# A change to a kernel

A Trainium2 kernel in raw Bass. Each change is traced through the code before it is run; then its result is given, and at the end why.

## The inputs

From the reference program:

~~~python
kernel_name = 'mk_xattn_ffn_d1_seqx_r8_af38a8'
~~~

The reference program's inputs, by name, type and shape:

~~~text
x: float32 [16, 256, 128]
ctx_1024: float32 [16, 1601, 128]
L0_xattn_q_w: float32 [128, 128]
L0_xattn_q_b: float32 [128]
L0_xattn_k_w: float32 [128, 128]
L0_xattn_k_b: float32 [128]
L0_xattn_v_w: float32 [128, 128]
L0_xattn_v_b: float32 [128]
L0_xattn_o_w: float32 [128, 128]
L0_xattn_o_b: float32 [128]
L0_ffn_router_w: float32 [8, 128]
L0_ffn_w1: float32 [8, 128, 512]
L0_ffn_w2: float32 [8, 512, 128]
~~~

## The kernel

This version passes the check below. Parts that the changes do not touch are left out, as marked.

~~~python
from contextlib import ExitStack
import numpy as np
import concourse.bass as bass
from concourse import mybir
F32 = mybir.dt.float32
F32R = mybir.dt.float32r
BF16 = mybir.dt.bfloat16
I32 = mybir.dt.int32
U32 = mybir.dt.uint32
ALU = mybir.AluOpType
ACT = mybir.ActivationFunctionType
AX = mybir.AxisListType.X
P = 128
BATCHES = 16
TOKENS = 256
CONTEXT = 1601
DIM = 128
HEADS = 16
HD = DIM // HEADS
BLOCK = 64
TILES = TOKENS // P
GROUPS = HEADS // 4
UNITS = GROUPS * TILES
EXPERTS = 8
HIDDEN = 512
ALL = BATCHES * TOKENS
CAPACITY = int(1.25 * ALL * 2 / EXPERTS) + 1
QUEUE = 1344
INIT_P = 64
INIT_R = QUEUE // INIT_P
USED = 1284
ROW = DIM + 2
EPS = 1e-5
MASKED = -1e30
FAR = float(1 << 20)
PARTS = 3
PAIRS = 6
FLAG_ROW = PAIRS * HD
MAX_ROWS = FLAG_ROW + 1
CONST_ROWS = P - FLAG_ROW
MASK_ROW = 64
KEY_TILE = [0, 0, 1, 2]
CHUNKS = [512, 512, USED - 1024]
FC = HIDDEN // P
IDENT, COSQ, SINQ, COSK, SINK = 0, P, P + TOKENS, P + 2 * TOKENS, P + 3 * TOKENS
EXPERT = P + 4 * TOKENS
LIMIT = EXPERT + 8
START = LIMIT + 8
TOK = START + 8
CONSTS = TOK + 2
WQ, WQR, WK, WKR, WV, WO, WR = (n * DIM for n in range(7))
WEIGHTS = WR + EXPERTS
def build(nc, x, ctx_in, weights, col_bias, row_bias, consts, consts16, q_rows, k_rows, w1, w2, out):
    scr_q = nc.dram_tensor("q_scratch", [2, MASK_ROW, HEADS * TOKENS], BF16).ap()
    scr_k = nc.dram_tensor("k_scratch", [2, FLAG_ROW, HEADS * TOKENS], BF16).ap()
    scr_m = nc.dram_tensor("maxima_scratch", [2, 2, 2, 16 * P], BF16).ap()
    queues = nc.dram_tensor("queues", [EXPERTS * QUEUE + 2 * ALL, ROW], F32).ap()
    es = ExitStack()
    with es:
        def sb(name, shape, dt=F32):
            return es.enter_context(nc.sbuf_tensor(name, shape, dt))
        def two(name, shape, dt=F32):
            return [sb(f"{name}{n}", shape, dt) for n in range(2)]
        def sem(name):
            return es.enter_context(nc.semaphore(name))
        bank = [es.enter_context(nc.psum_tensor(f"bank{n}", [P, 512], F32)) for n in range(8)]
# ... lines 67 to 70 left out
        rbias = sb("rbias", [P, DIM])
# ... lines 72 to 99 left out
        ctxT = sb("ctxT", [P, TOKENS])
        xres = two("xres", [P, TILES, DIM])
        x1 = two("x1", [P, TILES, DIM])
        stats2 = sb("stats2", [P, TILES, 6])
        mv2 = sb("mv2", [P, TILES, 2])
        var2 = sb("var2", [P, TILES])
        rstd2 = sb("rstd2", [P, TILES])
        rows = two("rows", [P, 2, TILES, ROW])
        base = two("base", [P, TILES, DIM])
        xn2T = sb("xn2T", [P, TOKENS])
# ... lines 110 to 119 left out
        picked = sb("picked", [P, 2, TILES, EXPERTS])
        index = two("index", [P, 2 * TILES], I32)
        mask_rows = sb("mask_rows", [P, 3, TOKENS], BF16)
        empty = sb("empty", [INIT_P, INIT_R, ROW])
# ... lines 124 to 136 left out
        with ExitStack() as packs:
            def pack_buffers(name, shape):
                return [packs.enter_context(nc.sbuf_tensor(f"{name}{n}", shape, BF16)) for n in range(2)]
# ... lines 140 to 143 left out
        S = {}
        for name in """consts_in masks_in pack_rows_in masks_made vbias_mm obias_s x_in c_in init_made spare_made init_out dump_out v_ones counted half_set
            stats1_s mv1_s var1_s rstd1_s xn1_s xt_mm xct_s q_mm k_mm roped_q roped_k qk_s part1 rest_s part2 part3
            scr_w packed0 packed1 packed2 packed3 a_mm max_s mparts mt_mm mt_s mscr_w m_packed0 m_packed1 v_mm v_s b_mm prob_s pv_mm csb_s
            ct_mm rec_s norm_s ctxt_mm ctxt_s y_mm xr_in xrb_s x1_s stats2_s mv2_s var2_s rstd2_s xn2_s
            rowcopy_s base_s tok_s base_out0 base_out1 xn2t_mm xn2t_s logit_mm top_s exp_gate gate_s both_s prefix_mm ranked
            router indexed past_dve past_pool past_sp scattered0 scattered1
            xs_in vacant_s tags_s w_in w_hi w_lo xt2_mm xt_hi xt_lo up_mm silu_s h_hi h_lo down_mm yt_s yt_mm ys_s added0 added1 added2""".split():
            S[name] = sem(name)
        block = es.enter_context(nc.Block())
        def after(eng, name, per, batch, n=None):
            n = per if n is None else n
            if isinstance(batch, int):
                if batch >= BATCHES:
                    batch, n = BATCHES - 1, per
                if batch * per + n <= 0:
                    return
            eng.wait_ge(S[name], batch * per + n)
        def after_same(eng, name, per, par, pair, ahead):
            n = pair + (par + ahead) // 2
            if not isinstance(n, int) or n >= 0:
                eng.wait_ge(S[f"{name}{(par + ahead) % 2}"], n * per + per)
        CONST_LOADS = 5 * 16
        PACK_ROWS = 6 * 16
        ROUTER = 11
        def apart(eng, name):
            eng.sem_inc(S[name], 1)
        def on(batch):
            return not isinstance(batch, int) or 0 <= batch < BATCHES
        FIRST, LOOP, END, LAST = -4, 2, 10, 18
        def steps(eng, body):
            for k in range(FIRST, LOOP):
                body(k, k % 2, k // 2)
            with eng.Fori(0, (END - LOOP) // 2) as n:
                body(n * 2 + LOOP, 0, n + LOOP // 2)
                body(n * 2 + (LOOP + 1), 1, n + LOOP // 2)
            for k in range(END, LAST):
                body(k, k % 2, k // 2)
        EX_LOOP, EX_END = 1, 7
        def experts(eng, body):
            body(0, 0)
            with eng.Fori(0, (EX_END - EX_LOOP) // 2) as n:
                body(n * 2 + EX_LOOP, 1)
                body(n * 2 + (EX_LOOP + 1), 0)
            body(7, 1)
        NCH = len(CHUNKS)
        def chunk_done(eng, name, per, e, c, n=None):
            n = per if n is None else n
            v = (e * NCH + c) * per + n
            if isinstance(e, int) and v <= 0:
                return
            eng.wait_ge(S[name], v)
        def added_all(eng, e):
            for c in range(NCH):
                eng.wait_ge(S[f"added{c}"], e * (16 * len(tiles_of(c))))
        def tiles_of(c):
            return [(4 * c + t, t * P, min(P, CHUNKS[c] - t * P)) for t in range(-(-CHUNKS[c] // P))]
        @block.sync
        def _(sp):
            def load_x(j, par):
                if not on(j):
                    return
                after(sp, "xn1_s", 2, j - 2)
                apart(sp, "past_sp")
                after(sp, "stats1_s", 2, j - 1)
                apart(sp, "past_sp")
                sp.dma_start(xin[par][:], x[j, :, :].rearrange("(t p) c -> p t c", p=P)).then_inc(S["x_in"], 16)
            def load_context(j, par):
                if not on(j):
                    return
                after(sp, "xt_mm", 1, j - 1)
                apart(sp, "past_sp")
                sp.dma_start(cin[par][:], ctx_in[j, 0:TOKENS, :].rearrange("(t p) c -> p t c", p=P)).then_inc(S["c_in"], 16)
# ... lines 217 to 220 left out
            sp.dma_start(cbias[:], col_bias).then_inc(S["consts_in"], 16)
            sp.dma_start(rbias[:], row_bias.unsqueeze(0).to_broadcast([P, DIM])).then_inc(S["consts_in"], 16)
            sp.dma_start(cst16[:], consts16).then_inc(S["consts_in"], 16)
            sp.dma_start(mask_rows[MASK_ROW:P, 0, :], q_rows[MASK_ROW - FLAG_ROW:, :]).then_inc(S["masks_in"], 16)
            sp.dma_start(mask_rows[MASK_ROW:P, 1:3, :], k_rows[MASK_ROW - FLAG_ROW:, :, :]).then_inc(S["masks_in"], 16)
            load_x(1, 1)
            for n in range(2):
                sp.dma_start(scr_q[n, FLAG_ROW:MASK_ROW, :].rearrange("r (h t) -> r h t", h=HEADS),
                             q_rows[0:MASK_ROW - FLAG_ROW, :].unsqueeze(1).to_broadcast(
                                 [MASK_ROW - FLAG_ROW, HEADS, TOKENS])).then_inc(S["pack_rows_in"], 16)
                for v in range(2):
                    sp.dma_start(k_pack[n][FLAG_ROW:MASK_ROW, v, :, :],
                                 k_rows[0:MASK_ROW - FLAG_ROW, v, :].unsqueeze(1).to_broadcast(
                                     [MASK_ROW - FLAG_ROW, HEADS, TOKENS])).then_inc(S["pack_rows_in"], 16)
            def empty_queues(first, last):
                for e in range(first, last):
                    sp.dma_start(queues[e * QUEUE:(e + 1) * QUEUE, :].rearrange("(p r) c -> p r c", p=INIT_P),
                                 empty[:]).then_inc(S["init_out"], 16)
            load_context(1, 1)
# ... lines 240 to 243 left out
            REST_OF_QUEUES = [(2, 4), (4, 6), (6, 7), (7, 8)]
            def parts_out(j, par, s):
# ... lines 246 to 248 left out
                if s == 0:
# ... lines 250 to 254 left out
                    for part, at, times in ((0, 0, 3), (1, 3, 2), (2, 5, 1)):
                        sp.dma_start(to[:, at:at + times, :],
                                     parts[:, part, 0, :].unsqueeze(1).to_broadcast([P, times, TOKENS])
                                     ).then_inc(S["scr_w"], 16)
                else:
                    for at, run in ((0, 3), (3, 2), (5, 1)):
                        sp.dma_start(to[:, at:at + run, :], parts[:, 0:run, 1, :]).then_inc(S["scr_w"], 16)
            def pack(j, par, quarter):
                if not on(j):
                    return
                if quarter == 0:
                    after(sp, "scr_w", 96, j)
                    apart(sp, "past_sp")
                after(sp, "b_mm", UNITS, j - 2, 2 * quarter + 2)
                apart(sp, "past_sp")
                hs = slice(4 * quarter, 4 * quarter + 4)
                cs = slice(4 * quarter * TOKENS, (4 * quarter + 4) * TOKENS)
                sp.dma_start(q_pack[par][0:MASK_ROW, hs, :].rearrange("p h t -> p (h t)"), scr_q[par, :, cs]
                             ).then_inc(S[f"packed{quarter}"], 16)
                sp.dma_start(k_pack[par][0:FLAG_ROW, :, hs, :].rearrange("p v h t -> p v (h t)"),
                             scr_k[par, :, cs].unsqueeze(1).to_broadcast([FLAG_ROW, 2, 4 * TOKENS])
                             ).then_inc(S[f"packed{quarter}"], 16)
            def maxima_out(j, par, half):
                if not on(j):
                    return
                after(sp, "mt_s", 2, j, half + 1)
                apart(sp, "past_sp")
                after(sp, f"m_packed{half}", 16, j - 2)
                sp.dma_start(scr_m[par, half].rearrange("s (r q) -> (s r) q", q=P), maxT[half][:]).then_inc(S["mscr_w"], 16)
            def maxima_in(j, par, half):
                if not on(j):
                    return
                after(sp, "mscr_w", 32, j, 16 * half + 16)
                sp.dma_start(q_pack[par][MAX_ROWS:MAX_ROWS + 2, 8 * half:8 * half + 8, :].rearrange("p h t -> p (h t)"),
                             scr_m[par, half]).then_inc(S[f"m_packed{half}"], 16)
            def body(k, par, pair):
                other = 1 - par
                if isinstance(k, int) and k == -2:
                    sp.wait_ge(S["pack_rows_in"], PACK_ROWS)
                pack(k + 1, other, 3)
                parts_out(k + 2, par, 0)
                parts_out(k + 2, par, 1)
                maxima_out(k, par, 1)
                maxima_in(k, par, 1)
                pack(k + 2, par, 0)
                if not (isinstance(k, int) and k == FIRST):
                    if not (isinstance(k, int) and k == FIRST + 1):
                        load_context(k + 4, par)
                    load_x(k + 5, other)
                maxima_out(k + 1, other, 0)
                pack(k + 2, par, 1)
                if on(k - 2):
                    after(sp, "base_s", 1, k - 2)
                    sp.dma_start(out[bass.ds((k - 2) * TOKENS, TOKENS), :].rearrange("(t p) c -> p t c", p=P),
                                 base[par][:]).then_inc(S[f"base_out{par}"], 16)
                maxima_in(k + 1, other, 0)
                if on(k):
                    after(sp, "x1_s", 1, k - 2)
                    apart(sp, "past_sp")
                    after(sp, "xrb_s", 1, k - 1)
                    apart(sp, "past_sp")
                    sp.dma_start(xres[par][:], x[k, :, :].rearrange("(t p) c -> p t c", p=P)).then_inc(S["xr_in"], 16)
                pack(k + 2, par, 2)
                if isinstance(k, int) and -2 <= k < LOOP:
                    empty_queues(*REST_OF_QUEUES[k + 2])
            steps(sp, body)
            def load_expert(e, par):
                if isinstance(e, int) and e >= EXPERTS:
                    return
                if not isinstance(e, int) or e >= 2:
                    sp.wait_ge(S["tags_s"], (e - 1) * 4)
                    apart(sp, "past_sp")
                chunk_done(sp, "xt2_mm", 1, e - 1, 0)
                apart(sp, "past_sp")
                start = e * QUEUE
                sp.dma_start(xs[par][:, 0:10, :],
                             queues[bass.ds(start, 10 * P), :].rearrange("(p t) c -> p t c", t=10)).then_inc(S["xs_in"], 16)
                sp.dma_start(xs[par][0:USED - 10 * P, 10, :],
                             queues[bass.ds(start + 10 * P, USED - 10 * P), :]).then_inc(S["xs_in"], 16)
            def load_weights(e, par):
                if isinstance(e, int) and e >= EXPERTS:
                    return
                if not isinstance(e, int) or e >= 2:
                    sp.wait_ge(S["w_lo"], (e - 1) * 2)
                    apart(sp, "past_sp")
                if not isinstance(e, int) or e >= 1:
                    sp.wait_ge(S["w_hi"], e * 2)
                    apart(sp, "past_sp")
                sp.dma_start(w1raw[par][:], w1[e, :, :]).then_inc(S["w_in"], 16)
                sp.dma_start(w2raw[par][:], w2[e, :, :].rearrange("(c f) h -> f c h", f=P)).then_inc(S["w_in"], 16)
            load_weights(0, 0)
            for n in range(2):
                sp.wait_ge(S[f"scattered{n}"], BATCHES // 2 * 2 * TILES * 16)
            load_expert(0, 0)
            def body2(e, par):
                load_weights(e + 1, 1 - par)
                load_expert(e + 1, 1 - par)
# ... lines 352 to 354 left out
            for n in range(2):
                sp.wait_ge(S[f"base_out{n}"], 16 * BATCHES // 2)
            added_all(sp, EXPERTS)
        @block.tensor
        def _(pe):
            def mm(o, l, r, start=True, stop=True):
                return nc.tensor.matmul(o, l, r, start=start, stop=stop)
            ab, bb, cb = bank[0:2], bank[2:4], bank[4]
            m0, m1, m2 = bank[5:8]
            def readers(k, *waits):
                for name, per, batch, n in (waits if isinstance(k, int) else waits[-1:]):
                    after(pe, name, per, batch, n)
            def in_turn(n, this, before):
                return before[n:] + this[:n]
            def m0_read(k, n):
                readers(k, *in_turn(n, [("v_s", 1, k + 1, 1), ("norm_s", 2, k - 1, 1), ("roped_q", 2, k + 3, 2),
                                        ("ranked", 1, k - 2, 1)],
                                    [("v_s", 1, k, 1), ("norm_s", 2, k - 2, 1), ("roped_q", 2, k + 2, 2),
                                     ("ranked", 1, k - 3, 1)]))
            def m1_read(k, n):
                readers(k, *in_turn(n, [("mt_s", 2, k, 2), ("xct_s", 1, k + 3, 1), ("norm_s", 2, k - 1, 2),
                                        ("mt_s", 2, k + 1, 1), ("ctxt_s", 1, k - 1, 1)],
                                    [("mt_s", 2, k - 1, 2), ("xct_s", 1, k + 2, 1), ("norm_s", 2, k - 2, 2),
                                     ("mt_s", 2, k, 1), ("ctxt_s", 1, k - 2, 1)]))
            def m2_read(k, n):
                readers(k, *in_turn(n, [("xn2t_s", 1, k - 2, 1), ("indexed", 2, k - 2, 2), ("roped_k", 2, k + 3, 2),
                                        ("x1_s", 1, k - 1, 1)],
                                    [("xn2t_s", 1, k - 3, 1), ("indexed", 2, k - 3, 2), ("roped_k", 2, k + 2, 2),
                                     ("x1_s", 1, k - 2, 1)]))
# ... lines 384 to 428 left out
            def values(k, par):
                j = k + 1
                if on(j):
                    m0_read(k, 0)
                    after(pe, "xct_s", 1, j)
                    for a in range(3):
                        last = mm(m0[:, a * P:(a + 1) * P], xcT[1 - par][:, TOKENS + BLOCK * a:TOKENS + BLOCK * a + P],
                                  wts[:, WV:WV + DIM])
                    last.then_inc(S["v_mm"], 1)
            def maxima_across(k, j, half, n):
                if on(j):
                    m1_read(k, n)
                    after(pe, "mparts", 4, j, 2 * half + 2)
                    nc.tensor.transpose(m1[0:32, 0:64].bitcast(BF16),
                                        max_parts[half][:].rearrange("p s h i -> p (s h i)"), ident16
                                        ).then_inc(S["mt_mm"], 1)
            def inputs_across(k, par):
                j = k + 3
                if on(j):
                    m1_read(k, 1)
                    after(pe, "xn1_s", 2, j)
                    after(pe, "c_in", 16, j)
                    for t in range(TILES):
                        nc.tensor.transpose(m1[:, t * P:(t + 1) * P], xn1[1 - par][:, t, :], ident)
                    for t in range(TILES):
                        last = nc.tensor.transpose(m1[:, (2 + t) * P:(3 + t) * P], cin[1 - par][:, t, :], ident)
                    last.then_inc(S["xt_mm"], 1)
            def project(k, par, m, w, wr, cols, name, free, n):
                if on(k + 3):
                    free(k, n)
                    after(pe, "xct_s", 1, k + 3)
                    mm(m[:, 0:TOKENS], wts[:, w:w + DIM], xcT[1 - par][:, cols:cols + TOKENS])
                    mm(m[:, TOKENS:2 * TOKENS], wts[:, wr:wr + DIM], xcT[1 - par][:, cols:cols + TOKENS]
                       ).then_inc(S[name], 1)
            def context_across(k, par, t):
                j = k - 1
                if on(j):
                    (m0_read if t == 0 else m1_read)(k, 1 + t)
                    after(pe, "csb_s", 2, j)
                    for g in range(GROUPS):
                        last = nc.tensor.transpose((m0, m1)[t][:, g * P:(g + 1) * P],
                                                   csb[1 - par][:, g, t * P:(t + 1) * P], ident)
                    last.then_inc(S["ct_mm"], 1)
            def body(k, par, pair):
                if isinstance(k, int) and k == -1:
                    pe.wait_ge(S["obias_s"], 1)
                for u in range(UNITS):
                    scores_by_key(k, par, u)
# ... lines 477 to 532 left out
            pe.wait_ge(S["consts_in"], CONST_LOADS)
            mm(cb[:, 0:DIM], cbias[:, 4:5].to_broadcast([P, P]), wts[:, WO:WO + DIM]).then_inc(S["vbias_mm"], 1)
            steps(pe, body)
            up, downs, xt, yt = bank[0:4], (bank[4], bank[7]), bank[5], bank[6]
            def rows_across(e, par, c):
                c0 = e * NCH + c
                if c == 0:
                    if isinstance(e, int) and e >= EXPERTS:
                        return
                    pe.wait_ge(S["xs_in"], e * 32 + 32)
                chunk_done(pe, "xt_hi", 1, e, c - 1)
                chunk_done(pe, "xt_lo", 1, e, c - 1)
                for t, col, n in tiles_of(c):
                    last = nc.tensor.transpose(xt[:, col:col + n], xs[par][0:n, t, 0:DIM], ident[0:n, 0:n])
                last.then_inc(S["xt2_mm"], 1)
            def hidden(e, par, c, sp_):
                n = CHUNKS[c]
                chunk_done(pe, "xt_lo", 1, e, c)
                if c == 0:
                    pe.wait_ge(S["w_lo"], 2 * e + 2)
                for f in range(FC):
                    chunk_done(pe, "h_hi", FC, e, c - 1, f + 1)
                    for i, (a, b) in enumerate(((0, 0), (1, 0), (0, 1))):
                        last = mm(up[f][:, 0:n], w1p[par][:, a, f * P:(f + 1) * P], xTp[sp_][:, b, 0:n], i == 0, i == 2)
                    last.then_inc(S["up_mm"], 1)
            def out_of_hidden(e, par, c, sp_):
                n = CHUNKS[c]
                down = downs[sp_]
                chunk_done(pe, "yt_s", 1, e, c - 2)
                for f in range(FC):
                    chunk_done(pe, "h_lo", FC, e, c, f + 1)
                    for i, (a, b) in enumerate(((0, 0), (1, 0), (0, 1))):
                        last = mm(down[:, 0:n], w2p[par][:, a, f, :], hidp[sp_][:, b, f, 0:n],
                                  f == 0 and i == 0, f == FC - 1 and i == 2)
                last.then_inc(S["down_mm"], 1)
            def results_across(e, c, sp_):
                chunk_done(pe, "yt_s", 1, e, c)
                chunk_done(pe, "ys_s", 1, e, c - 1)
                for t, col, n in tiles_of(c):
                    last = nc.tensor.transpose(yt[0:n, (col // P) * DIM:(col // P + 1) * DIM], yT[sp_][:, col:col + n], ident)
                last.then_inc(S["yt_mm"], 1)
# ... lines 574 to 590 left out
            def e_par(par):
                return par * NCH
# ... lines 593 to 600 left out
        def _(act):
            bb, cb = bank[2:4], bank[4]
            m0, m1, m2 = bank[5:8]
            def exponentials(k, par, u):
                if not on(k):
                    return
                after(act, "b_mm", UNITS, k, u + 1)
                after(act, "pv_mm", UNITS, k, u - 1)
                nc.scalar.activation(probs[u % 2][:], bb[u % 2][:], ACT.Exp).then_inc(S["prob_s"], 1)
            def copy_sums(j, par, p):
                if not on(j):
                    return
                after(act, "pv_mm", UNITS, j, 4 * p + 4)
                after(act, "ct_mm", 2, j - 2)
                nc.scalar.copy(csb[par][:, 2 * p:2 * p + 2, :].rearrange("p g t -> p (g t)"), cb[:]).then_inc(S["csb_s"], 1)
            def copy_maxima(j, half):
                if not on(j):
                    return
                after(act, "mt_mm", 2, j, half + 1)
                after(act, "mscr_w", 32, j - 1, 16 * half + 16)
                nc.scalar.copy(maxT[half][:], m1[0:32, 0:64].bitcast(BF16)).then_inc(S["mt_s"], 1)
            def body(k, par, pair):
                copy_maxima(k, 1)
                exponentials(k, par, 0)
                if isinstance(k, int) and k == -1:
                    act.wait_ge(S["v_ones"], 4)
                if on(k + 1):
                    after(act, "v_mm", 1, k + 1)
                    after(act, "pv_mm", UNITS, k - 1)
                    nc.scalar.copy(v_sb[1 - par][:, :, :, 0:HD],
                                   m0[:, 0:3 * P].rearrange("p (a h c) -> p a h c", a=3, c=HD)).then_inc(S["v_s"], 1)
                copy_sums(k - 1, 1 - par, 1)
                exponentials(k, par, 1)
                if on(k + 3):
                    after(act, "xt_mm", 1, k + 3)
                    after(act, "v_mm", 1, k + 1)
                    nc.scalar.copy(xcT[1 - par][:], m1[:]).then_inc(S["xct_s"], 1)
                exponentials(k, par, 2)
                if on(k - 2):
                    after(act, "xn2t_mm", 1, k - 2)
                    after(act, "logit_mm", 1, k - 3)
                    nc.scalar.copy(xn2T[:], m2[:, 0:TOKENS]).then_inc(S["xn2t_s"], 1)
                if on(k - 2):
                    after(act, "xn2_s", 2, k - 2)
                    nc.scalar.copy(rows[par][:, 1, :, 0:DIM], rows[par][:, 0, :, 0:DIM]).then_inc(S["rowcopy_s"], 1)
                exponentials(k, par, 3)
                copy_maxima(k + 1, 0)
                exponentials(k, par, 4)
                copy_sums(k, par, 0)
                if on(k - 2):
                    after(act, "top_s", 1, k - 2)
                    nc.scalar.activation(ediff[:], diff[:], ACT.Exp).then_inc(S["exp_gate"], 1)
                exponentials(k, par, 5)
                if on(k - 1):
                    after(act, "ctxt_mm", 1, k - 1)
                    after(act, "y_mm", 1, k - 2)
                    nc.scalar.copy(ctxT[:], m1[:, 0:TOKENS]).then_inc(S["ctxt_s"], 1)
                exponentials(k, par, 6)
                if on(k + 3):
                    after(act, "qk_s", 1, k + 3)
                    after(act, "scr_w", 96, k + 2)
                    nc.scalar.copy(parts[:, 0, :, :], qk[:]).then_inc(S["part1"], 1)
                exponentials(k, par, 7)
                if on(k + 3):
                    after(act, "rest_s", 1, k + 3)
                    nc.scalar.copy(parts[:, 1, :, :], rest[:]).then_inc(S["part2"], 1)
            steps(act, body)
            up, downs, xt = bank[0:4], (bank[4], bank[7]), bank[5]
            def split_rows(e, c, s):
                if isinstance(e, int) and e >= EXPERTS:
                    return
                chunk_done(act, "xt2_mm", 1, e, c)
                chunk_done(act, "up_mm", FC, e, c - 2)
                nc.scalar.copy(xTp[s][:, 0, 0:CHUNKS[c]], xt[:, 0:CHUNKS[c]]).then_inc(S["xt_hi"], 1)
            def split_weights(e, par):
                if isinstance(e, int) and e >= EXPERTS:
                    return
                act.wait_ge(S["w_in"], 32 * e + 32)
                chunk_done(act, "down_mm", 1, e - 2, NCH - 1)
                nc.scalar.copy(w1p[par][:, 0, :], w1raw[par][:]).then_inc(S["w_hi"], 1)
                nc.scalar.copy(w2p[par][:, 0, :, :], w2raw[par][:]).then_inc(S["w_hi"], 1)
            def copy_results(e, c, s):
                chunk_done(act, "down_mm", 1, e, c)
                chunk_done(act, "yt_mm", 1, e, c - 2)
                nc.scalar.copy(yT[s][:, 0:CHUNKS[c]], downs[s][:, 0:CHUNKS[c]]).then_inc(S["yt_s"], 1)
# ... lines 686 to 714 left out
        def _(dve):
# ... lines 716 to 718 left out
            def maximum(j, par, u):
                if not on(j):
                    return
                hg, i2 = divmod(u, TILES)
                after(dve, "a_mm", UNITS, j, u + 1)
                if u == 0:
                    after(dve, "mparts", 4, j - 2)
                v.reduce_max(maxima[par][:, 4 * hg:4 * hg + 4, i2],
                             ab[u % 2][:].rearrange("p (h c) -> p h c", c=P), AX).then_inc(S["max_s"], 1)
            def maximum_parts(j, par, half, n):
                if not on(j):
                    return
                src = maxima[par][:, 8 * half:8 * half + 8, :]
                if n == 0:
                    after(dve, "max_s", UNITS, j, 4 * half + 4)
                    after(dve, "mt_mm", 2, j - 1, half + 1)
                    v.tensor_scalar(max_parts[half][:, 0, :, :], src, -1.0, None, ALU.mult).then_inc(S["mparts"], 1)
                else:
                    after(dve, "mparts", 4, j, 2 * half + 1)
                    v.scalar_tensor_tensor(max_parts[half][:, 1, :, :], src, -1.0, max_parts[half][:, 0, :, :],
                                           ALU.mult, ALU.subtract).then_inc(S["mparts"], 1)
            def norm1(k, par, n):
# ... lines 741 to 755 left out
                elif n == 2:
                    after(dve, "mv1_s", 2, j)
                    after(dve, "rstd1_s", 1, j - 1)
                    v.tensor_scalar(var1[:], mv1[:, :, 1], EPS, None, ALU.add).then_inc(S["var1_s"], 1)
                else:
                    after(dve, "rstd1_s", 1, j)
# ... lines 762 to 765 left out
            def norm2(k, par, n):
# ... lines 767 to 781 left out
                else:
                    after(dve, "mv2_s", 2, j)
                    after(dve, "rstd2_s", 1, j - 1)
                    v.tensor_scalar(var2[:], mv2[:, :, 1], EPS, None, ALU.add).then_inc(S["var2_s"], 1)
            def normalise_result(k, par, pair, t):
                j = k - 2
                if not on(j):
                    return
                if t == 0:
                    after(dve, "rstd2_s", 1, j)
                    after_same(dve, "scattered", 64, par, pair, -4)
                    after_same(dve, "base_out", 16, par, pair, -4)
                v.tensor_scalar(rows[par][:, 0, t, 0:DIM], x1[par][:, t, :], mv2[:, t, 0:1], rstd2[:, t:t + 1],
                                ALU.subtract, ALU.mult).then_inc(S["xn2_s"], 1)
# ... lines 796 to 811 left out
            def rope(k, name, mms, m, which, c0, b0, i):
                if not on(k + 3):
                    return
                if i == 0:
                    after(dve, mms, 1, k + 3)
                    after(dve, "qk_s", 1, k + 2)
                v.scalar_tensor_tensor((straight, turned)[i][:, which, :], m[:, i * TOKENS:(i + 1) * TOKENS],
                                       cbias[:, b0 + i:b0 + i + 1], cst[:, c0 + i * TOKENS:c0 + (i + 1) * TOKENS],
                                       ALU.add, ALU.mult).then_inc(S[name], 1)
            def route(k, par, n):
                j = k - 2
                if not on(j):
                    return
                def done(ins):
                    ins.then_inc(S["router"], 1)
                def need(count):
                    after(dve, "router", ROUTER, j, count)
# ... lines 829 to 848 left out
                elif n == 3:
                    need(3)
                    after(dve, "prefix_mm", 1, j - 1)
                    v.tensor_tensor(both16[:], chosen[:, 0, :, :], chosen[:, 1, :, :], ALU.add).then_inc(S["both_s"], 1)
                elif n == 4:
                    after(dve, "prefix_mm", 1, j)
# ... lines 855 to 861 left out
                    done(v.tensor_tensor(over[:], place[:], cst[:, LIMIT:LIMIT + 8].unsqueeze(1).to_broadcast(
                        [P, TILES, EXPERTS]), ALU.is_ge))
                    v.tensor_tensor(count[:], count[:], m0[:, 16:24], ALU.add).then_inc(S["ranked"], 1)
                elif n == 5:
                    need(6)
# ... lines 867 to 869 left out
                elif n == 6:
# ... lines 871 to 873 left out
                    need(8)
                    v.tensor_copy(rows[par][:, 0, :, DIM], gate[:, 1, :]).then_inc(S["gate_s"], 1)
                    v.tensor_tensor(rows[par][:, 1, :, DIM], gate[:, 1, :], ediff[:], ALU.mult).then_inc(S["gate_s"], 1)
                else:
                    need(9)
                    with nc.allow_low_precision(reason="places are whole numbers below 2**24"):
                        done(v.reduce_sum(sums[:], picked[:].rearrange("p s t e -> p (s t) e"), AX))
                        need(10)
                        v.tensor_tensor(index[par][:], sums[:], nowhere[:], ALU.min).then_inc(S["gate_s"], 1)
                    after(dve, "gate_s", 3, j)
                    done(v.tensor_scalar(nowhere[:], nowhere[:], float(2 * TOKENS), None, ALU.add))
            def masks(n):
                if n == 0:
                    dve.wait_ge(S["masks_in"], 32)
                for dst, src in ((q_pack[n], 0), (k_pack[n][:, 0], 1), (k_pack[n][:, 1], 2)):
                    v.tensor_copy(dst[MASK_ROW:P], mask_rows[MASK_ROW:P, src, :].unsqueeze(1).to_broadcast(
                        [P - MASK_ROW, HEADS, TOKENS])).then_inc(S["masks_made"], 1)
            def start():
                dve.wait_ge(S["vbias_mm"], 1)
                v.tensor_tensor(rbias[:], rbias[:], cb[:, 0:DIM], ALU.add).then_inc(S["obias_s"], 1)
            def body(k, par, pair):
                other = 1 - par
                maximum(k + 1, other, 1)
                norm1(k, par, 0)
                normalise_result(k, par, pair, 0)
                normalise_result(k, par, pair, 1)
                maximum(k + 1, other, 2)
                norm1(k, par, 1)
                maximum(k + 1, other, 3)
                context(k)
                maximum_parts(k + 1, other, 0, 0)
                norm1(k, par, 2)
                maximum_parts(k + 1, other, 0, 1)
                route(k, par, 0)
                maximum(k + 1, other, 4)
                route(k, par, 1)
                rope(k, "roped_q", "q_mm", m0, 0, COSQ, 0, 0)
                route(k, par, 2)
                rope(k, "roped_q", "q_mm", m0, 0, COSQ, 0, 1)
                route(k, par, 3)
                maximum(k + 1, other, 5)
                norm1(k, par, 3)
                if isinstance(k, int) and k == FIRST:
                    start()
                rope(k, "roped_k", "k_mm", m2, 1, COSK, 2, 0)
                rope(k, "roped_k", "k_mm", m2, 1, COSK, 2, 1)
                if isinstance(k, int) and -3 <= k < -1:
                    masks(k + 3)
                maximum(k + 1, other, 6)
                route(k, par, 4)
                route(k, par, 5)
                route(k, par, 6)
                maximum(k + 1, other, 7)
                route(k, par, 7)
                maximum_parts(k + 1, other, 1, 0)
                if on(k - 1):
                    after(dve, "y_mm", 1, k - 1)
                    after(dve, "xrb_s", 1, k - 1)
                    after(dve, "base_s", 1, k - 3)
                    v.tensor_tensor(x1[other][:].rearrange("p t c -> p (t c)"),
                                    xres[other][:].rearrange("p t c -> p (t c)"), m2[:, 0:TOKENS], ALU.add
                                    ).then_inc(S["x1_s"], 1)
                maximum_parts(k + 1, other, 1, 1)
                norm2(k, par, 0)
                maximum(k + 2, par, 0)
                norm2(k, par, 1)
                norm2(k, par, 2)
            steps(dve, body)
            xt, yt = bank[5], bank[6]
            def rest_of_rows(e, c, s):
                if isinstance(e, int) and e >= EXPERTS:
                    return
                chunk_done(dve, "xt_hi", 1, e, c)
                v.tensor_tensor(xTp[s][:, 1, 0:CHUNKS[c]], xt[:, 0:CHUNKS[c]], xTp[s][:, 0, 0:CHUNKS[c]].bitcast(F32),
                                ALU.subtract).then_inc(S["xt_lo"], 1)
            def rest_of_weights(e, par):
                if isinstance(e, int) and e >= EXPERTS:
                    return
                dve.wait_ge(S["w_hi"], 2 * e + 2)
                v.tensor_tensor(w1p[par][:, 1, :], w1raw[par][:], w1p[par][:, 0, :].bitcast(F32), ALU.subtract
                                ).then_inc(S["w_lo"], 1)
                v.tensor_tensor(w2p[par][:, 1, :, :], w2raw[par][:], w2p[par][:, 0, :, :].bitcast(F32), ALU.subtract
                                ).then_inc(S["w_lo"], 1)
            def weigh_results(e, par, c, s):
                chunk_done(dve, "yt_mm", 1, e, c)
                if isinstance(e, int) or c == 0:
                    dve.wait_ge(S["tags_s"], 4 * e + 4)
                back, since = (c - 2) % NCH, e if c >= 2 else e - 1
                if not isinstance(e, int) or since >= 0:
                    each = 16 * len(tiles_of(back))
                    dve.wait_ge(S[f"added{back}"], since * each + each)
# ... lines 965 to 967 left out
                ins = v.tensor_tensor(ys[s][:, 0:m, :], yt[:, 0:m * DIM].rearrange("p (t c) -> p t c", c=DIM),
                                      row_gate[par][:, t0:t0 + m].unsqueeze(2).to_broadcast([P, m, DIM]), ALU.mult)
                for t, col, n in part:
                    i = col // P
                    ins = v.tensor_tensor(ys[s][0:n, i, :], yt[0:n, i * DIM:(i + 1) * DIM],
                                          row_gate[par][0:n, t:t + 1].to_broadcast([n, DIM]), ALU.mult)
                ins.then_inc(S["ys_s"], 1)
            rest_of_weights(0, 0)
            rest_of_rows(0, 0, 0)
            def body2(e, par):
                first = isinstance(e, int) and e == 0
                for c in range(NCH):
                    s = (par * NCH + c) % 2
# ... lines 981 to 987 left out
                        chunk_done(dve, "h_hi", FC, e, c, f + 1)
                        v.tensor_tensor(hidp[s][:, 1, f, 0:CHUNKS[c]], hid[s][:, f, 0:CHUNKS[c]],
                                        hidp[s][:, 0, f, 0:CHUNKS[c]].bitcast(F32), ALU.subtract
                                        ).then_inc(S["h_lo"], 1)
                    if c >= 2:
                        weigh_results(e, par, c - 2, s)
                    elif not first:
                        weigh_results(e - 1, 1 - par, c + 1, s)
                    if c == 0:
                        rest_of_weights(e + 1, 1 - par)
            experts(dve, body2)
            e = EXPERTS - 1
            s = (NCH * EXPERTS - 1) % 2
            weigh_results(e, e % 2, NCH - 2, 1 - s)
            weigh_results(e, e % 2, NCH - 1, s)
        @block.gpsimd
        def _(pool):
            g = nc.gpsimd
            g.memset(half_neg[:], -0.5).then_inc(S["half_set"], 1)
            g.memset(empty[:], 0.0).then_inc(S["init_made"], 1)
            g.iota(spare_i[:], pattern=[[1, 11]], base=ALL + 1, channel_multiplier=10).then_inc(S["spare_made"], 1)
            pool.wait_ge(S["spare_made"], 1)
            g.tensor_copy(spare[:], spare_i[:]).then_inc(S["spare_made"], 1)
            pool.wait_ge(S["half_set"], 1)
            def rows_out(k, par):
                j = k - 2
                if not on(j):
                    return
                pool.wait_ge(S["init_out"], 16 * EXPERTS)
                after(pool, "gate_s", 3, j)
                after(pool, "rowcopy_s", 1, j)
                after(pool, "tok_s", 2, j)
                apart(pool, "past_pool")
                for n in range(2 * TILES):
                    g.indirect_dma_start(queues, bass.IndirectOffsetOnAxis(ap=index[par][:, n:n + 1], axis=0),
                                         rows[par][:, n // TILES, n % TILES, :], None, compute_op=ALU.add
                                         ).then_inc(S[f"scattered{par}"], 16)
            def start():
                for n in range(2):
                    g.memset(v_sb[n][:], 0.0).then_inc(S["v_ones"], 1)
                pool.wait_ge(S["v_ones"], 2)
                for n in range(2):
                    g.memset(v_sb[n][:, :, :, HD:2 * HD], 1.0).then_inc(S["v_ones"], 1)
                pool.wait_ge(S["consts_in"], CONST_LOADS)
                g.tensor_copy(count[:], cst[:, START:START + 8]).then_inc(S["counted"], 1)
                for choice in range(2):
                    g.tensor_scalar(nowhere[:, choice * TILES:(choice + 1) * TILES], cst[:, TOK:TOK + TILES], 2.0,
                                    float(EXPERTS * QUEUE + choice), ALU.mult, ALU.add).then_inc(S["counted"], 1)
                g.tensor_scalar(tok[:], cst[:, TOK:TOK + 2], 1.0, None, ALU.add).then_inc(S["half_set"], 1)
                pool.wait_ge(S["half_set"], 2)
            def body(k, par, pair):
                if on(k - 2):
                    j = k - 2
                    after(pool, "xn2_s", 2, j)
                    apart(pool, "past_pool")
                    g.tensor_tensor(base[par][:], x1[par][:], rows[par][:, 0, :, 0:DIM], ALU.add).then_inc(S["base_s"], 1)
                    after(pool, "tok_s", 2, j - 1)
                    apart(pool, "past_pool")
                    g.tensor_copy(rows[par][:, :, :, DIM + 1],
                                  tok[:].unsqueeze(1).to_broadcast([P, 2, TILES])).then_inc(S["tok_s"], 1)
                    after(pool, "tok_s", 2, j, 1)
                    apart(pool, "past_pool")
                    g.tensor_scalar(tok[:], tok[:], float(TOKENS), None, ALU.add).then_inc(S["tok_s"], 1)
                if on(k + 4):
                    after(pool, "var1_s", 1, k + 4)
                    after(pool, "xn1_s", 2, k + 3)
                    g.tensor_tensor(rstd1[:], var1[:], half_neg[:], ALU.pow).then_inc(S["rstd1_s"], 1)
                if on(k - 1):
                    after(pool, "xr_in", 16, k - 1)
                    pool.wait_ge(S["obias_s"], 1)
                    g.tensor_tensor(xres[1 - par][:], xres[1 - par][:],
                                    rbias[:].unsqueeze(1).to_broadcast([P, TILES, DIM]), ALU.add
                                    ).then_inc(S["xrb_s"], 1)
                if isinstance(k, int) and k == FIRST:
                    start()
                if on(k + 3):
                    after(pool, "roped_q", 2, k + 3)
                    after(pool, "roped_k", 2, k + 3)
                    after(pool, "part1", 1, k + 2)
                    after(pool, "rest_s", 1, k + 2)
                    g.tensor_tensor(qk[:], straight[:], turned[:], ALU.add).then_inc(S["qk_s"], 1)
                    after(pool, "part1", 1, k + 3)
                    after(pool, "part2", 1, k + 2)
                    g.tensor_tensor(rest[:], qk[:], parts[:, 0, :, :], ALU.subtract).then_inc(S["rest_s"], 1)
                if on(k + 3):
                    after(pool, "part2", 1, k + 3)
                    g.tensor_tensor(parts[:, 2, :, :], rest[:], parts[:, 1, :, :], ALU.subtract).then_inc(S["part3"], 1)
                if on(k - 1):
                    after(pool, "var2_s", 1, k - 1)
                    after(pool, "xn2_s", 2, k - 2)
                    g.tensor_tensor(rstd2[:], var2[:], half_neg[:], ALU.pow).then_inc(S["rstd2_s"], 1)
                rows_out(k, par)
            steps(pool, body)
            for n in range(2):
                pool.wait_ge(S[f"base_out{n}"], 16 * BATCHES // 2)
            pool.wait_ge(S["dump_out"], 16)
            def body2(e, par):
                pool.wait_ge(S["xs_in"], e * 32 + 32)
                if not isinstance(e, int) or e > 0:
                    added_all(pool, e - 1)
                apart(pool, "past_pool")
                for n, a, b in ((P, 0, 10), (USED - 10 * P, 10, 11)):
                    g.tensor_copy(row_gate[par][0:n, a:b], xs[par][0:n, a:b, DIM]).then_inc(S["tags_s"], 1)
                    pool.wait_ge(S["spare_made"], 2)
                    g.tensor_scalar(vacant[0:n, a:b], xs[par][0:n, a:b, DIM + 1], 0.0, None, ALU.is_equal
                                    ).then_inc(S["vacant_s"], 1)
                    pool.wait_ge(S["vacant_s"], e * 6 + 3 * (a // 10) + 1)
                    apart(pool, "past_pool")
                    g.tensor_tensor(vacant[0:n, a:b], vacant[0:n, a:b], spare[0:n, a:b], ALU.mult).then_inc(S["vacant_s"], 1)
                    pool.wait_ge(S["vacant_s"], e * 6 + 3 * (a // 10) + 2)
                    apart(pool, "past_pool")
                    g.tensor_tensor(vacant[0:n, a:b], vacant[0:n, a:b], xs[par][0:n, a:b, DIM + 1], ALU.add
                                    ).then_inc(S["vacant_s"], 1)
                    pool.wait_ge(S["vacant_s"], e * 6 + 3 * (a // 10) + 3)
                    apart(pool, "past_pool")
                    g.tensor_scalar(row_token[par][0:n, a:b], vacant[0:n, a:b], -1.0, None, ALU.add).then_inc(S["tags_s"], 1)
                for c in range(NCH):
                    s = (par * NCH + c) % 2
                    chunk_done(pool, "ys_s", 1, e, c)
                    if c == 0:
                        pool.wait_ge(S["tags_s"], 4 * e + 4)
                    if c == 0 and (not isinstance(e, int) or e > 0):
                        added_all(pool, e)
                    apart(pool, "past_pool")
                    for t, col, n in tiles_of(c):
                        g.indirect_dma_start(out, bass.IndirectOffsetOnAxis(
                            ap=row_token[par][0:n, t:t + 1], axis=0),
                            ys[s][0:n, col // P, :], None, compute_op=ALU.add).then_inc(S[f"added{c}"], 16)
            experts(pool, body2)
            added_all(pool, EXPERTS)
def shape_constants():
# ... lines 1119 to 1122 left out
    freqs = (f(1.0) / f(10000.0) ** (np.arange(half, dtype=f) / f(half))).astype(f)
    ang = np.arange(TOKENS, dtype=f)[None, :] * freqs[(np.arange(P) // HEADS) % half][:, None]
    cos, sin = np.cos(ang).astype(f), np.sin(ang).astype(f)
    sin = np.where((np.arange(P) // HEADS < half)[:, None], -sin, sin)
    scale = f(HD ** -0.5)
    c[:, COSQ:COSQ + TOKENS], c[:, SINQ:SINQ + TOKENS] = cos * scale, sin * scale
# ... lines 1129 to 1132 left out
    c[:, START:START + 8] = e * QUEUE
    c[:, TOK:TOK + 2] = np.arange(P)[:, None] + np.arange(TILES) * P
    c16 = np.zeros((P, 3 * P), f)
    c16[:, 0:P] = np.eye(P)
# ... lines 1137 to 1140 left out
    q[0] = t < BLOCK
    q[MASK_ROW - FLAG_ROW:] = (t % BLOCK)[None, :] == np.arange(BLOCK)[:, None]
    k = np.zeros((CONST_ROWS, 2, TOKENS), f)
    k[0] = np.where(t // BLOCK == 1, MASKED, 0)
    k[1:3] = 1
    j, r = np.arange(BLOCK)[:, None], (t % BLOCK)[None, :]
    for odd in range(2):
        under = (t // BLOCK % 2 == odd)[None, :]
        k[MASK_ROW - FLAG_ROW:, odd] = np.where(np.where(under, r <= j, r >= j), 0, MASKED)
    b = mybir.dt.np(BF16)
    return c, c16.astype(b), q.astype(b), k.astype(b)
def kernel(x, ctx_1024, L0_xattn_q_w, L0_xattn_q_b, L0_xattn_k_w, L0_xattn_k_b, L0_xattn_v_w, L0_xattn_v_b,
# ... lines 1153 to 1155 left out
    def by_dim(w, turn):
        a = np.asarray(w).reshape((HEADS, HD) + np.asarray(w).shape[1:])
        if turn:
            a = np.concatenate([a[:, HD // 2:], a[:, :HD // 2]], axis=1)
        a = np.swapaxes(a, 0, 1)
        return a.reshape((DIM,) + a.shape[2:])
# ... lines 1162 to 1174 left out
    ins = [nc.dram_tensor(n, a.shape, mybir.dt.from_np(a.dtype), kind="ExternalInput").ap() for n, a in arrays.items()]
    out = nc.dram_tensor("out", [ALL + QUEUE, DIM], F32, kind="ExternalOutput").ap()
# ... lines 1177 to 1180 left out
~~~

## The check

Each version is built for the chip and then run in the instruction-level simulator with its race detector on. The run must end, and the outputs must be finite and agree with the reference within bounds. A version can fail by a data race, a semaphore race, a deadlock, NaN or inf, wrong values, a read of memory that it has not written, or a refusal by the build. The simulator fills memory that was never written with NaN and refuses most reads of bytes that still belong to an earlier tile.

## Change 1, to the kernel above

~~~diff
--- before.py
+++ after.py
@@ -170,7 +170,8 @@
             eng.sem_inc(S[name], 1)
         def on(batch):
             return not isinstance(batch, int) or 0 <= batch < BATCHES
-        FIRST, LOOP, END, LAST = -4, 2, 10, 18
+        FIRST, LOOP, END, LAST = -4, 4, 10, 18
+        DRAIN = BATCHES - 3
         def steps(eng, body):
             for k in range(FIRST, LOOP):
                 body(k, k % 2, k // 2)
@@ -315,7 +316,7 @@
                     apart(sp, "past_sp")
                     sp.dma_start(xres[par][:], x[k, :, :].rearrange("(t p) c -> p t c", p=P)).then_inc(S["xr_in"], 16)
                 pack(k + 2, par, 2)
-                if isinstance(k, int) and -2 <= k < LOOP:
+                if isinstance(k, int) and -2 <= k < 2:
                     empty_queues(*REST_OF_QUEUES[k + 2])
             steps(sp, body)
             def load_expert(e, par):
@@ -1009,8 +1010,7 @@
             pool.wait_ge(S["spare_made"], 1)
             g.tensor_copy(spare[:], spare_i[:]).then_inc(S["spare_made"], 1)
             pool.wait_ge(S["half_set"], 1)
-            def rows_out(k, par):
-                j = k - 2
+            def rows_ready(j, par):
                 if not on(j):
                     return
                 pool.wait_ge(S["init_out"], 16 * EXPERTS)
@@ -1018,10 +1018,12 @@
                 after(pool, "rowcopy_s", 1, j)
                 after(pool, "tok_s", 2, j)
                 apart(pool, "past_pool")
-                for n in range(2 * TILES):
-                    g.indirect_dma_start(queues, bass.IndirectOffsetOnAxis(ap=index[par][:, n:n + 1], axis=0),
-                                         rows[par][:, n // TILES, n % TILES, :], None, compute_op=ALU.add
-                                         ).then_inc(S[f"scattered{par}"], 16)
+            def row_out(j, par, n):
+                if not on(j):
+                    return
+                g.indirect_dma_start(queues, bass.IndirectOffsetOnAxis(ap=index[par][:, n:n + 1], axis=0),
+                                     rows[par][:, n // TILES, n % TILES, :], None, compute_op=ALU.add
+                                     ).then_inc(S[f"scattered{par}"], 16)
             def start():
                 for n in range(2):
                     g.memset(v_sb[n][:], 0.0).then_inc(S["v_ones"], 1)
@@ -1036,6 +1038,17 @@
                 g.tensor_scalar(tok[:], cst[:, TOK:TOK + 2], 1.0, None, ALU.add).then_inc(S["half_set"], 1)
                 pool.wait_ge(S["half_set"], 2)
             def body(k, par, pair):
+                other = 1 - par
+                late = not isinstance(k, int) or k <= DRAIN
+                if on(k - 1):
+                    after(pool, "xr_in", 16, k - 1)
+                    pool.wait_ge(S["obias_s"], 1)
+                    g.tensor_tensor(xres[other][:], xres[other][:],
+                                    rbias[:].unsqueeze(1).to_broadcast([P, TILES, DIM]), ALU.add
+                                    ).then_inc(S["xrb_s"], 1)
+                if late:
+                    rows_ready(k - 3, other)
+                    row_out(k - 3, other, 0)
                 if on(k - 2):
                     j = k - 2
                     after(pool, "xn2_s", 2, j)
@@ -1052,12 +1065,8 @@
                     after(pool, "var1_s", 1, k + 4)
                     after(pool, "xn1_s", 2, k + 3)
                     g.tensor_tensor(rstd1[:], var1[:], half_neg[:], ALU.pow).then_inc(S["rstd1_s"], 1)
-                if on(k - 1):
-                    after(pool, "xr_in", 16, k - 1)
-                    pool.wait_ge(S["obias_s"], 1)
-                    g.tensor_tensor(xres[1 - par][:], xres[1 - par][:],
-                                    rbias[:].unsqueeze(1).to_broadcast([P, TILES, DIM]), ALU.add
-                                    ).then_inc(S["xrb_s"], 1)
+                if late:
+                    row_out(k - 3, other, 1)
                 if isinstance(k, int) and k == FIRST:
                     start()
                 if on(k + 3):
@@ -1066,9 +1075,14 @@
                     after(pool, "part1", 1, k + 2)
                     after(pool, "rest_s", 1, k + 2)
                     g.tensor_tensor(qk[:], straight[:], turned[:], ALU.add).then_inc(S["qk_s"], 1)
+                if late:
+                    row_out(k - 3, other, 2)
+                if on(k + 3):
                     after(pool, "part1", 1, k + 3)
                     after(pool, "part2", 1, k + 2)
                     g.tensor_tensor(rest[:], qk[:], parts[:, 0, :, :], ALU.subtract).then_inc(S["rest_s"], 1)
+                if late:
+                    row_out(k - 3, other, 3)
                 if on(k + 3):
                     after(pool, "part2", 1, k + 3)
                     g.tensor_tensor(parts[:, 2, :, :], rest[:], parts[:, 1, :, :], ALU.subtract).then_inc(S["part3"], 1)
@@ -1076,7 +1090,10 @@
                     after(pool, "var2_s", 1, k - 1)
                     after(pool, "xn2_s", 2, k - 2)
                     g.tensor_tensor(rstd2[:], var2[:], half_neg[:], ALU.pow).then_inc(S["rstd2_s"], 1)
-                rows_out(k, par)
+                if isinstance(k, int) and k >= DRAIN:
+                    rows_ready(k - 2, par)
+                    for n in range(2 * TILES):
+                        row_out(k - 2, par, n)
             steps(pool, body)
             for n in range(2):
                 pool.wait_ge(S[f"base_out{n}"], 16 * BATCHES // 2)
~~~

### Trace

1. The hunks in order.
 - Hunk 1: `LOOP` goes from 2 to 4 and `DRAIN = 13` is new. This affects `steps` on every engine.
 - Hunk 2: the `empty_queues` guard is now `k < 2` instead of `k < LOOP`. It touches `init_out`.
 - Hunks 3 and 4: `rows_out` is split into `rows_ready(j, par)`, which holds the waits on `init_out`, `gate_s`, `rowcopy_s` and `tok_s`, and `row_out(j, par, n)`, one scatter from `rows`/`index` to `queues` on `scattered{par}`.
 - Hunk 5: in the Pool body, the `xrb_s` add on `xres[other]` moves to the front, followed by `rows_ready(k - 3, other)` and scatter 0.
 - Hunk 6: the old add is removed, and scatter 1 follows the `rstd1` power.
 - Hunk 7: scatter 2 follows `qk`, and scatter 3 follows `rest`.
 - Hunk 8: for `k >= DRAIN`, batch `k - 2` is scattered at the end of the body.

2. Loop split. `steps` runs Python k = -4..3, then `Fori(0, 3)`, then k = 10..17. The trips give `n*2+4` and `n*2+5`, so k = 4,5 / 6,7 / 8,9, with pair `n + 2` = 2, 3, 4. For k = 9, par is 1 and pair is 4, and 2*4+1 = 9. Each k is visited once with the right parity.

3. Could k = 2 and 3, now integers, behave differently?
 - `on` is true for every index in 0..15 and false otherwise, so it guards correctly.
 - `after_same(..., -4)` at k = 2 gives n = 1 + (-4)//2 = -1 and skips. The symbolic form waited for 0, which is equivalent.
 - `readers` now takes all its waits rather than the last. At k = 2, `("ranked", 1, k - 3, 1)` gives -1*1+1 = 0 and returns. `xn2t_s` and `indexed` of k - 3 come to 0 and return as well; the others name batches that the same body or an earlier one produces, in the turn that `in_turn` builds, as k = 0, 1 and 10 do.
 - The `empty_queues` guard stays at k = -2..1, which matches the four entries of `REST_OF_QUEUES`. Without hunk 2, k = 2 would index entry 4. The guard closes that.
 - Parts of the PE and DVE bodies that might mention `LOOP` are left out and are not guessed at.

4. Is each batch scattered exactly once? `late` holds for k <= 13 and gives j = k - 3. At k = -4..2, j is negative and returns. At k = 3, j = 0; at k = 4, j = 1; at k = 13, j = 10. The tail gives k = 13 → 11, 14 → 12, 15 → 13, 16 → 14, 17 → 15. The union is 0..15 with no repeat. In the Fori, `late` is true through `not isinstance`, and the tail branch is absent. Per parity there are 8 batches of 64, or 512, which is what SP awaits: `BATCHES // 2 * 2 * TILES * 16` = 8*2*2*16 = 512.

5. Buffer parity. Batch k-2 writes `rows[par]` and `index[par]`, so batch k-3 sits in `[1 - par]`, which is `other`. At k = 3, batch 0 needs index 0 and other = 0. At k = 13, batch 10 uses other = 0 and batch 11 uses par = 1. The semaphore suffix follows the same value.

6. Are the scatter's inputs complete?
 - At k = 6, j = 3: `gate_s` >= 12, the third increment of DVE body 5, which comes after `index` and both gate columns.
 - `rowcopy_s` >= 4 comes from ACT body 5.
 - `tok_s` >= 8 comes from Pool body 5.
 - The DVE feature half is ordered through `xn2_s`, which the rowcopy and base both await.
 - Scatters 1 to 3 come later on the same Pool queue, behind those waits, and the buffers between them are `rows[par]`, `tok`, `base`, `rstd1`, `qk` and `rest`. None is `rows[other]` or `index[other]`.

7. Can anything overwrite `rows[other]` while the later scatters are in flight? The next writer is `normalise_result` for batch k-1 in DVE body k+1. For k+1 = 7, par is 1, pair is 3, and n = 3 + (-3)//2 = 1. The wait is `scattered1` >= 128, that is batches 1 and 3 in full. Batch 3 was scattered in Pool body 6. ACT's rowcopy and Pool's token copy for batch 5 await `xn2_s` >= 12, behind that wait. `index[1]` is written by the later `route(k, par, 7)` on DVE. The full count means landed data, as the Trainium skill's DMA page states. No race remains there.

8. Slack has shrunk: DVE body k now needs scatters made in Pool body k-1. Is there a cycle? Before scatter 3 of body k-1, Pool waits, among others, for:
 - `xr_in` of batch k-2;
 - `xn2_s` of batch k-3;
 - `var1_s` of batch k+3;
 - `roped_q`/`roped_k` of batch k+2;
 - `part1` of batch k+2 and `part2` of batch k+1.
 
 The DVE items belong to DVE body k-1 or earlier, since `rope` serves batch (k-1)+3. `part1` of k+2 is in ACT body k-1, after `exponentials(k-1, ·, 6)` and the `ctxt_mm` copy. The printed PE read waits of body k-1 name `norm_s`, `ranked`, `mt_s`, `xct_s` and `x1_s` values produced in DVE or ACT body k-1 or before. ACT body k-1 itself awaits `xn2_s` of batch k-3, which is DVE body k-1. Every edge points to body k-1 or below, so DVE body k is not on its own path.

9. Does scatter 0 ahead of `rstd1` stall DVE in a circle? In Pool body k, `rows_ready(k - 3)` needs `gate_s` of batch k-3 from DVE body k-1's `route(…, 7)`. DVE body k needs `rstd1_s` at `norm1(k, par, 3)`, which is later. DVE body k-1 needs only the `rstd1_s` from Pool body k-1. The order holds.

10. The moved add. `xr_in` >= 16*(k-1)+16 comes from SP body k-1. That SP load awaits, among others, `x1_s` of k-3, `xrb_s` of k-2, `base_s` of k-3, and score and maxima items of body k-1. None of these needs Pool body k. At k = 1 it needs `obias_s` from DVE body -4, and `start()` on Pool runs at k = -4. `xres[other]` is next read by DVE after `xrb_s`. SP body k awaits `xrb_s` of k-1 before issuing the next `xr_in` load, so two loads cannot fill one count.

11. What went with the removal of the end-of-body waits? Pool may enter body k+1 before `gate_s` and `rowcopy_s` of batch k-2. The accesses there carry their own waits:
 - the add by `xr_in`;
 - `base` by `xn2_s`, behind DVE's `base_out` wait;
 - the token copy by `tok_s` and `xn2_s`;
 - `rstd1` by `var1_s` and `xn1_s`;
 - `rstd2` by `var2_s` and `xn2_s`.
 
 The Pool core-order warning does not bite. `rest` reads `qk` after `part1` of k+3, and that copy awaits `qk_s`.

12. Semaphore fill on `scattered{par}`. Batch j+2's scatters await its `gate_s`, which DVE issues after waiting for batch j's full count. At the junction, batch 10 on `scattered0` is issued in Pool body 13, and DVE body 14 waits for 5*64+64 = 384 before batch 12 can follow. Batch 11 on `scattered1` goes out at the end of Pool body 13, before the wait of DVE body 15, while DVE body 13 had already waited for batch 9 (320). The counts are unambiguous.

13. Accumulating scatters of neighbouring batches could overlap before the change as well. The code adds two batches back to back at k = 13. Do they share rows? Places come from the running `count`, and overflow rows from `nowhere`, which advances by 512 per batch, so the targets are distinct. The zeroed queues precede through `init_out` >= 128, awaited by each `rows_ready`.

14. Operands are unchanged in shape and engine, and no space is added. The riskiest new access is the late read of `rows[other]` by scatter 3. It is closed by `after_same(dve, "scattered", 64, par, pair, -4)`. No fault was found on the printed lines. The remaining doubt is a `LOOP` dependence or a cross-body wait in the left-out lines. The forecast is a pass.

Verdict before the run: it passes the check (chance of passing: 87 in 100).

### Result

The version passed the check. It also gave the right result on a Trainium2 chip.

## Why change 1 passed

A near version read memory that it had not written, or went out of bounds:

~~~text
RuntimeError: Attempt to read data for sbuf tensor index1 (id: 74) accessed memory that's uninitialized
~~~

From that version to this one:

~~~diff
--- before.py
+++ after.py
@@ -171,5 +171,5 @@
         def on(batch):
             return not isinstance(batch, int) or 0 <= batch < BATCHES
-        FIRST, LOOP, END, LAST = -4, 2, 10, 18
+        FIRST, LOOP, END, LAST = -4, 4, 10, 18
         DRAIN = BATCHES - 3
         def steps(eng, body):
@@ -317,5 +317,5 @@
                     sp.dma_start(xres[par][:], x[k, :, :].rearrange("(t p) c -> p t c", p=P)).then_inc(S["xr_in"], 16)
                 pack(k + 2, par, 2)
-                if isinstance(k, int) and -2 <= k < LOOP:
+                if isinstance(k, int) and -2 <= k < 2:
                     empty_queues(*REST_OF_QUEUES[k + 2])
             steps(sp, body)
~~~

The risk sits at trip k = 2. The Pool body now scatters batch `k - 3` with `row_out(k - 3, other, n)`, and at k = 2 that is batch -1. Only `if not on(j): return` skips it. The code's rule decides: `on` returns true for anything that is not an `int`, so a trip inside `eng.Fori` is never skipped.

In the near version `LOOP` was 2, so k = 2 was the first `Fori` trip. `late` and `on(k - 3)` both held. The waits did not help: `gate_s` for batch -1 is -1*3 + 3 = 0, and `rowcopy_s` and `tok_s` also come to 0. With par 0, `other` is 1, so the first scatter read `index[1]`, which no batch had written. Batch 1, its first writer, is routed in DVE body 3. The message names `index1`, and that fits; the trip itself is inferred, since the message prints none.

`FIRST, LOOP, END, LAST = -4, 4, 10, 18` makes k = 2 and 3 Python integers. Now `on(-1)` is false at k = 2, k = 3 scatters batch 0, and the first `Fori` trip, k = 4, scatters batch 1. Before the change `rows_out` used `j = k - 2`, so starting the loop at 2 gave batch 0 and was safe.

The trace in hindsight. Steps 2 and 4 decide it: integer trips run to k = 3, and "at k = -4..2, j is negative and returns". They never say that a symbolic k = 2 would not return. Step 3 asked about danger in k = 2 and 3 becoming integers, while the danger lay in their staying symbolic.

Step 9 is false in "DVE body k-1 needs only the `rstd1_s` from Pool body k-1". That body also awaits `xrb_s` for batch k-2, which Pool body k-1 produces.

Step 13 rests on left-out lines of `route` for distinct rows, and step 8 on PE bodies partly left out. The pass settles the doubt about a `LOOP` dependence or a cross-body wait there for the simulator, and the separate chip run gave the right result.

To carry over. When work in a software-pipelined body is delayed by one more trip, check the first symbolic loop trip: a guard such as `on` that only tests Python integers skips nothing there, and a wait for batch -1 comes to 0.
